# A change to a kernel

A Trainium2 kernel in raw Bass. Each change is traced through the code before it is run; then its result is given, and at the end why.

## The inputs

The reference program's inputs, by name, type and shape:

~~~text
L0_attn_x: float32 [4, 2048, 512]
L0_attn_ln_g: float32 [512]
L0_attn_ln_b: float32 [512]
L0_attn_W_qkv: float32 [512, 1536]
L0_attn_b_qkv: float32 [1536]
L0_attn_W_gate: float32 [512, 512]
L0_attn_b_gate: float32 [512]
L0_attn_W_proj: float32 [512, 512]
L0_attn_b_proj: float32 [512]
L0_ffn_U1: float32 [512, 128]
L0_ffn_V1: float32 [128, 2048]
L0_ffn_b1: float32 [2048]
L0_ffn_U2: float32 [2048, 128]
L0_ffn_V2: float32 [128, 512]
L0_ffn_b2: float32 [512]
~~~

## The kernel

This version passes the check below. Parts that the changes do not touch are left out, as marked.

~~~python
import concourse.bass as bass
from concourse import mybir
from contextlib import ExitStack
F32 = mybir.dt.float32
F32R = mybir.dt.float32r
ALU = mybir.AluOpType
ACT = mybir.ActivationFunctionType
AX = mybir.AxisListType
P = 128
BATCHES = 4
SEQ = 2048
DM = 512
HEAD = 32
DFF = 2048
RANK = 128
KT = DM // P
HPG = P // HEAD
FT = DFF // P
PAIRS = FT // 2
CHUNKS = BATCHES * SEQ // P
POSITIONS = SEQ // P
GROUP = 2 * P
GROUPS = CHUNKS // 2
EPS = 1e-5
NH = DM // HEAD
class Chunk:
    def __init__(self, p, off):
        self.p, self.off = p, off
        self.slot = off % 4
        self.half = off % 2
        m = 4 * p + off if isinstance(p, int) else None
        self.exists = m is None or 0 <= m < CHUNKS
        self.first = m is not None and m < BATCHES
        self.row = (p + off // 4) * P
    def done(self, per=1, i=1):
        return self.p * (4 * per) + (per * self.off + i)
    def dmas(self):
        return self.p * 16 + 16 * (self.off // 4 + 1)
class Group:
    def __init__(self, p, off):
        self.p, self.off = p, off
        g = 2 * p + off if isinstance(p, int) else None
        self.exists = g is None or 0 <= g < GROUPS
    def done(self, per=1, i=1):
        return self.p * (2 * per) + (per * self.off + i)
    def chunk(self, a):
        return Chunk(self.p, 2 * self.off + a)
def wait(eng, sem, value):
    if isinstance(value, int) and value <= 0:
        return
    eng.wait_ge(sem, value)
def is_last(p):
    return isinstance(p, int) and p == POSITIONS
def steps(step):
    for p in range(POSITIONS + 1):
        for b in range(BATCHES):
            step(p, b)
def block_kernel(nc, x, ln_g, ln_b, w_qkv, b_qkv, w_gate, b_gate, w_proj, b_proj,
                 u1, v1, b1, u2, v2, b2, out, carry_dram):
    ctx = ExitStack()
    with ctx:
        def sb(name, shape, dt=F32):
            return ctx.enter_context(nc.sbuf_tensor(name, shape, dt))
        def sb_over(name, over, shape, dt):
            with nc.sbuf_tensor(name, shape, F32) as first:
                pass
            return first, sb(over, shape, dt)
        def sem(name):
            return ctx.enter_context(nc.semaphore(name))
# ... lines 70 to 75 left out
        GATE, KEY, QUERY, VALUE = range(4)
        bias = sb("bias", [P, 4, DM])
# ... lines 78 to 86 left out
        x1s = sb("x1s", [P, 4, DM])
        zs = sb("zs", [P, DM])
        gate = sb("gate", [P, DM])
        keys = sb("keys", [P, 2, DM])
        values = sb("values", [P, 2, DM])
        queries = sb("queries", [P, DM])
# ... lines 93 to 102 left out
        query_t, key_t = sb("query_t", [P, KT, P]), sb("key_t", [P, KT, P])
        ot_hi, ot_lo = sb("ot_hi", [P, KT, P], F32R), sb("ot_lo", [P, KT, P], F32R)
        state_bd = sb("state_bd", [P, 4, KT, P])
        probs = sb("probs", [P, HPG, KT * P])
# ... lines 107 to 109 left out
        h_hi = sb("h_hi", [P, 2, 2 * GROUP], F32R)
        h_full, h_lo = sb_over("h_full", "h_lo", [P, 2, 2 * GROUP], F32R)
        lnb_wide = probs[:, 0, :].rearrange("p (k n) -> p k n", k=KT)
        def bank(name):
            return ctx.enter_context(nc.psum_tensor(name, [P, DM], F32))
        ps_a = bank("ps_a")
        ps_b = bank("ps_b")
        ps_t = bank("ps_t")
        ps_c = bank("ps_c")
        ps_d = bank("ps_d")
        ps_h = [bank("ps_h0"), bank("ps_h1")]
        ps_q = bank("ps_q")
        ps_scores = [ps_c, ps_d, ps_t, ps_a]
        names = """vectors_turned cols_ready stage_hi stage_lo stage_bias consts_pool state_zero
            biases late_biases vectors wide bias_ready
            x_stats x_small z_ready xb_ready tz_done zt_hi_ready zt_ready
            gate_done gate_evac gate_sig gate_scale_ready
            key_done key_steps key_ready key_hi_ready key_lo_ready
            query_done query_steps value_done value_ready
            sums_done den_steps tk_done key_t_ready tq_done query_t_ready
            scores_done probs_ready state_done state_ready ot_done ot_hi_ready ot_ready
            y_done x1_steps x1_small z1_ready x1b_ready tx_done x1t_hi_ready x1t_ready
            p_done pt_hi_ready pt_ready h_done h_full_ready h_hi_ready h_lo_ready
            qacc_done qt_hi_ready qt_ready result_done result_ready carry_in""".split()
        s = {n: sem(n) for n in names}
        x_in = [sem(f"x_in{i}") for i in range(4)]
        stored = [sem(f"stored{i}") for i in range(4)]
        carry_out = [sem(f"carry_out{i}") for i in range(4)]
        stage_in = [sem(f"stage_in{i}") for i in range(6)]
        wq_v = w_qkv.rearrange("(k p) n -> k p n", p=P)
        wg_v = w_gate.rearrange("(k p) n -> k p n", p=P)
        tiles = [(wg_v[k, :, :], wx_hi[:, k, GATE, :], wx_lo[:, k, GATE, :], None, None) for k in range(KT)]
        for group, third in ((KEY, 1), (QUERY, 0), (VALUE, 2)):
            tiles += [(wq_v[k, :, third * DM:(third + 1) * DM], wx_hi[:, k, group, :],
                       wx_lo[:, k, group, :], k, group) for k in range(KT)]
        wp_v = w_proj.rearrange("(k p) n -> k p n", p=P)
        tiles += [(wp_v[k, :, :], wp_hi[:, k, :], wp_lo[:, k, :], None, None) for k in range(KT)]
        flat = "p k n -> p (k n)"
        tiles.append((u1.rearrange("(k p) n -> p k n", p=P), u1_hi[:, :, :].rearrange(flat),
                      u1_lo[:, :, :].rearrange(flat), None, None))
        for i in range(FT // 4):
            four = slice(4 * i, 4 * i + 4)
            tiles.append((v1[:, i * DM:(i + 1) * DM], v1_hi[:, four, :].rearrange(flat),
                          v1_lo[:, four, :].rearrange(flat), None, None))
        for i in range(FT // 4):
            four = slice(4 * i, 4 * i + 4)
            tiles.append((u2[i * DM:(i + 1) * DM, :].rearrange("(k p) n -> p k n", p=P),
                          u2_hi[:, four, :].rearrange(flat), u2_lo[:, four, :].rearrange(flat), None, None))
        tiles.append((v2, v2_hi[:, :], v2_lo[:, :], None, None))
        FIRST = 4 * KT
        early_tiles = range(FIRST, FIRST + 3)
        late_tiles = [range(FIRST + 3, FIRST + 9), range(FIRST + 9, FIRST + 12), range(FIRST + 12, len(tiles))]
        def stage(t):
            i = t % 6
            return x1s[:, i, :] if i < 4 else h_full[:, i - 4, :]
        with_bias = [t for t, tile in enumerate(tiles) if tile[4] is not None]
        bias_order = [KEY, QUERY, VALUE]
        bias_banks = [ps_c, ps_d, ps_h[0]]
        block = ctx.enter_context(nc.Block())
        @block.sync
        def _(sp):
            def load_x(c):
                if not c.exists:
                    return
                wait(sp, s["x1_steps"], Chunk(c.p, c.off - 4).done(3, 1))
                sp.dma_start(xs[:, c.slot, :], x[c.slot, bass.ds(c.row, P), :]).then_inc(x_in[c.slot], 16)
            def store(c):
                sp.wait_ge(s["result_ready"], c.done())
                sp.dma_start(out[c.slot, bass.ds(c.row, P), :], x1s[:, c.slot, :]).then_inc(stored[c.slot], 16)
            at = 0
            for v, k in ((b1, FT), (ln_g, KT), (ln_b, KT)):
                sp.dma_start(vector_rows[at:at + k, :], v.rearrange("(k p) -> k p", p=P))\
                    .then_inc(s["vectors"], 16)
                at += k
            def load_tiles(ts):
                for t in ts:
                    src, slot = tiles[t][0], stage(t)
                    if t >= 6:
                        sp.wait_ge(s["stage_lo"], t - 5)
                        used = sum(w <= t - 6 for w in with_bias)
                        if used:
                            sp.wait_ge(s["stage_bias"], used)
                    dst = slot if len(src.shape) == 2 else slot.rearrange("p (k n) -> p k n", k=src.shape[1])
                    sp.dma_start(dst, src).then_inc(stage_in[t % 6], 16)
            load_x(Chunk(0, 0))
            load_tiles(range(8))
            load_x(Chunk(0, 1))
            load_tiles(range(8, FIRST))
            load_x(Chunk(0, 2))
            load_tiles(range(FIRST, FIRST + 6))
            def step(p, b):
                if isinstance(p, int) and 4 * p + b < 2:
                    load_tiles((range(FIRST + 6, FIRST + 9), range(FIRST + 9, len(tiles)))[b])
                if b % 2:
                    g = Group(p, (b - 5) // 2)
                    for a in range(2):
                        if g.exists:
                            store(g.chunk(a))
                c = Chunk(p, b)
                if c.exists:
                    sp.wait_ge(s["den_steps"], c.done(6, 2))
                    sp.dma_start(carry_dram[c.slot:c.slot + 1, :], key_sums[P - 1:P, :])\
                        .then_inc(carry_out[c.slot], 16)
                after = Chunk(p, b + 1)
                if after.exists and not after.first:
                    sp.wait_ge(carry_out[c.slot], c.dmas())
                    sp.dma_start(key_sums[:, :], carry_dram[after.slot:after.slot + 1, :].broadcast_to([P, DM]))\
                        .then_inc(s["carry_in"], 16)
                load_x(Chunk(p, b + 3))
            steps(step)
            for i in range(4):
                sp.wait_ge(stored[i], 16 * POSITIONS)
                sp.wait_ge(carry_out[i], 16 * POSITIONS)
        @block.gpsimd
        def _(pool):
            E = nc.gpsimd
            E.memset(causal, 1.0).then_inc(s["consts_pool"], 1)
            E.memset(ident[:, :], 0.0).then_inc(s["consts_pool"], 1)
            E.memset(minus_half[:, :], -0.5).then_inc(s["consts_pool"], 1)
            E.memset(eps_col[:, :], EPS).then_inc(s["consts_pool"], 1)
            E.memset(probs[:, 0, :], 1.0).then_inc(s["consts_pool"], 1)
            pool.wait_ge(s["consts_pool"], 5)
            E.affine_select(out=causal_r[:, :], in_=causal, compare_op=ALU.is_ge, fill=0.0, base=0,
                            pattern=[[1, P]], channel_multiplier=-1).then_inc(s["consts_pool"], 1)
            E.affine_select(out=ident[:, :], in_=ident[:, :], compare_op=ALU.not_equal, fill=1.0, base=0,
                            pattern=[[-1, P]], channel_multiplier=1).then_inc(s["consts_pool"], 1)
            pool.wait_ge(s["cols_ready"], 1)
            for k in range(KT):
                E.tensor_scalar(lnb_wide[:, k, :], lnb_wide[:, k, :], lnb_cols[:, k:k + 1], 0.0,
                                ALU.mult, ALU.add).then_inc(s["wide"], 1)
            def tiny(out_, a, b, op, sem_):
                E.tensor_tensor(out_, a, b, op).then_inc(sem_, 1)
# ... lines 242 to 258 left out
            def add_bias(c):
                if c.exists:
                    pool.wait_ge(s["z_ready"], c.done())
                    E.tensor_tensor(xs[:, c.slot, :], xs[:, c.slot, :], bias_proj[:, :], ALU.add)\
                        .then_inc(s["xb_ready"], 1)
            pool.wait_ge(s["consts_pool"], 7)
            small_stats(Chunk(0, 0))
            small_stats(Chunk(0, 1))
            pool.wait_ge(s["late_biases"], 16 * 2)
            add_bias(Chunk(0, 0))
            def h_tail(g, i):
                pool.wait_ge(s["h_hi_ready"], g.done(PAIRS, i + 1))
                E.tensor_tensor(h_lo[:, i % 2, :], h_full[:, i % 2, :], h_hi[:, i % 2, :].bitcast(F32),
                                ALU.subtract).then_inc(s["h_lo_ready"], 1)
            def step(p, b):
                n, c, d = Chunk(p, b), Chunk(p, b - 1), Chunk(p, b - 2)
                ffn = Group(p, (b - 3) // 2) if b % 2 else Group(p, (b - 4) // 2)
                pairs = range(4) if b % 2 else range(4, 8)
                if d.exists:
                    pool.wait_ge(s["z1_ready"], d.done())
                    E.tensor_tensor(x1s[:, d.slot, :], x1s[:, d.slot, :], bias_out[:, :], ALU.add)\
                        .then_inc(s["x1b_ready"], 1)
                if ffn.exists and b % 2 == 0 and not is_last(p):
                    h_tail(ffn, pairs[0])
                if n.exists:
                    eps_wide = eps_col[:, :].broadcast_to([P, DM])
                    pool.wait_ge(s["key_steps"], n.done(3, 3))
                    E.tensor_tensor(keys[:, n.half, :], keys[:, n.half, :], eps_wide, ALU.add)\
                        .then_inc(s["key_ready"], 1)
                if ffn.exists and not is_last(p):
                    if b % 2:
                        h_tail(ffn, pairs[0])
                    h_tail(ffn, pairs[1])
                add_bias(Chunk(p, b + 1))
                if n.exists:
                    pool.wait_ge(s["key_hi_ready"], n.done())
                    E.tensor_tensor(key_lo[:, :], keys[:, n.half, :], key_hi[:, :].bitcast(F32),
                                    ALU.subtract).then_inc(s["key_lo_ready"], 1)
                if ffn.exists and not is_last(p):
                    h_tail(ffn, pairs[2])
                    h_tail(ffn, pairs[3])
                if c.exists:
                    pool.wait_ge(s["x1_steps"], c.done(3, 3))
                    wait(pool, s["z1_ready"], d.done())
                    tiny(small1[:, 0:1], moments1[:, 1:2], eps_col[:, :], ALU.add, s["x1_small"])
                    pool.wait_ge(s["x1_small"], c.done(2, 1))
                    tiny(small1[:, 1:2], small1[:, 0:1], minus_half[:, :], ALU.pow, s["x1_small"])
                small_stats(Chunk(p, b + 2))
            steps(step)
        @block.scalar
        def _(act):
            E = nc.scalar
            act.dma_start(bias[:, GATE, :], b_gate.rearrange("(a n) -> a n", a=1).broadcast_to([P, DM]))\
                .then_inc(s["biases"], 16)
            act.wait_ge(s["vectors_turned"], 1)
            E.activation(cols[:, :], ps_q[:, 0:FT + 2 * KT], ACT.Copy).then_inc(s["cols_ready"], 1)
            act.wait_ge(s["cols_ready"], 1)
            def z_head(c):
                if c.exists:
                    act.wait_ge(s["tz_done"], c.done())
                    E.activation(zt_hi[:, :, :].rearrange(flat), ps_t[:, :], ACT.Copy)\
                        .then_inc(s["zt_hi_ready"], 1)
            def tile_heads(ts):
                for t in ts:
                    _, hi, _, k, _ = tiles[t]
                    act.wait_ge(stage_in[t % 6], 16 * (t // 6 + 1))
                    scale = 1.0 if k is None else g_cols[:, k:k + 1]
                    E.activation(hi, stage(t), ACT.Copy, scale=scale).then_inc(s["stage_hi"], 1)
            tile_heads(range(KT))
            z_head(Chunk(0, 0))
            tile_heads(range(KT, 6))
            b_row = b_qkv.rearrange("(a n) -> a n", a=1)
            for group, third in ((KEY, 1), (QUERY, 0), (VALUE, 2)):
                act.dma_start(bias[:, group, :], b_row[:, third * DM:(third + 1) * DM].broadcast_to([P, DM]))\
                    .then_inc(s["biases"], 16)
            tile_heads(range(6, FIRST))
            act.dma_start(bias_proj[:, :], b_proj.rearrange("(a n) -> a n", a=1).broadcast_to([P, DM]))\
                .then_inc(s["late_biases"], 16)
            act.dma_start(bias_out[:, :], b2.rearrange("(a n) -> a n", a=1).broadcast_to([P, DM]))\
                .then_inc(s["late_biases"], 16)
            def gelu(g, i):
                act.wait_ge(s["h_done"], g.done(PAIRS, i + 1))
                for a in range(2):
                    last = E.activation(h_full[:, i % 2, a * GROUP:(a + 1) * GROUP],
                                        ps_h[i % 2][:, a * GROUP:(a + 1) * GROUP], ACT.Gelu_apprx_tanh,
                                        bias=b1_cols[:, 2 * i + a:2 * i + a + 1])
                last.then_inc(s["h_full_ready"], 1)
            def step(p, b):
                n, c, d = Chunk(p, b), Chunk(p, b - 1), Chunk(p, b - 2)
                ffn = Group(p, (b - 3) // 2) if b % 2 else Group(p, (b - 4) // 2)
                pairs = range(4) if b % 2 else range(4, 8)
                if c.exists:
                    act.wait_ge(s["tq_done"], c.done())
                    E.activation(query_t[:, :, :].rearrange(flat), ps_t[:, :], ACT.Copy)\
                        .then_inc(s["query_t_ready"], 1)
                if n.exists:
                    act.wait_ge(s["gate_evac"], n.done())
                    E.activation(gate[:, :], gate[:, :], ACT.Sigmoid, accum_out=gate_sum[:, :])\
                        .then_inc(s["gate_sig"], 1)
                if isinstance(p, int) and 4 * p + b == 0:
                    tile_heads(early_tiles)
                if d.exists:
                    act.wait_ge(s["tx_done"], d.done())
                    E.activation(x1t_hi[:, :, d.half * P:(d.half + 1) * P],
                                 ps_t[:, :].rearrange("p (k n) -> p k n", k=KT), ACT.Copy)\
                        .then_inc(s["x1t_hi_ready"], 1)
                if c.exists:
                    act.wait_ge(s["tk_done"], c.done())
                    E.activation(key_t[:, :, :].rearrange(flat), ps_t[:, :], ACT.Copy)\
                        .then_inc(s["key_t_ready"], 1)
                if b % 2 and ffn.exists:
                    act.wait_ge(s["p_done"], ffn.done())
                    E.activation(pt_hi[:, :], ps_c[:, 0:GROUP], ACT.Copy).then_inc(s["pt_hi_ready"], 1)
                if ffn.exists and b % 2 == 0:
                    gelu(ffn, pairs[0])
                if ffn.exists and b % 2:
                    gelu(ffn, pairs[0])
                if ffn.exists:
                    gelu(ffn, pairs[1])
                if n.exists:
                    act.wait_ge(s["key_ready"], n.done())
                    E.activation(key_hi[:, :], keys[:, n.half, :], ACT.Copy).then_inc(s["key_hi_ready"], 1)
                if ffn.exists:
                    gelu(ffn, pairs[2])
                if c.exists:
                    act.wait_ge(s["ot_done"], c.done())
                    E.activation(ot_hi[:, :, :].rearrange(flat), ps_b[:, :], ACT.Copy)\
                        .then_inc(s["ot_hi_ready"], 1)
                z_head(Chunk(p, b + 1))
                if ffn.exists:
                    gelu(ffn, pairs[3])
                    if b % 2 == 0:
                        act.wait_ge(s["qacc_done"], ffn.done())
                        E.activation(qt_hi[:, :], ps_q[:, 0:GROUP], ACT.Copy).then_inc(s["qt_hi_ready"], 1)
                if isinstance(p, int) and 4 * p + b < 3:
                    tile_heads(late_tiles[b])
            steps(step)
        @block.vector
        def _(dve):
            E = nc.vector
            def x_stats_wait(c):
                if c.exists:
                    dve.wait_ge(x_in[c.slot], c.dmas())
                    wait(dve, s["x_small"], Chunk(c.p, c.off - 4).done(6, 6))
            def x_stats(c):
                if c.exists:
                    E.bn_stats(stats[:, c.slot, :], xs[:, c.slot, :]).then_inc(s["x_stats"], 1)
            def x_moments(c):
                if c.exists:
                    E.bn_aggr(moments[:, c.slot, :], stats[:, c.slot, :]).then_inc(s["x_stats"], 1)
            def x_norm(c):
                if c.exists:
                    dve.wait_ge(s["x_small"], c.done(6, 2))
                    before = Chunk(c.p, c.off - 3)
                    if before.exists:
                        dve.wait_ge(s["tx_done"], before.done())
                    E.tensor_scalar(zs[:, :], xs[:, c.slot, :], moments[:, c.slot, 0:1], small[:, c.slot, 1:2],
                                    ALU.subtract, ALU.mult).then_inc(s["z_ready"], 1)
            E.memset(state_bd[:, :, :, :].rearrange("p b k n -> p (b k n)"), 0.0).then_inc(s["state_zero"], 1)
            def first_stats(m):
                x_stats_wait(Chunk(0, m))
                x_stats(Chunk(0, m))
                dve.wait_ge(s["x_stats"], 2 * m + 1)
                x_moments(Chunk(0, m))
            first_stats(0)
            x_norm(Chunk(0, 0))
            dve.wait_ge(s["cols_ready"], 1)
            def z_tail(c):
                if c.exists:
                    dve.wait_ge(s["zt_hi_ready"], c.done())
                    E.tensor_tensor(zt_lo[:, :, :].rearrange(flat), ps_t[:, :],
                                    zt_hi[:, :, :].rearrange(flat).bitcast(F32), ALU.subtract)\
                        .then_inc(s["zt_ready"], 1)
            def tile_tails(ts):
                for t in ts:
                    _, hi, lo, k, _ = tiles[t]
                    dve.wait_ge(s["stage_hi"], t + 1)
                    if k is None:
                        E.tensor_tensor(lo, stage(t), hi.bitcast(F32), ALU.subtract)\
                            .then_inc(s["stage_lo"], 1)
                    else:
                        E.scalar_tensor_tensor(out=lo, in0=stage(t), scalar=g_cols[:, k:k + 1],
                                               in1=hi.bitcast(F32), op0=ALU.mult, op1=ALU.subtract)\
                            .then_inc(s["stage_lo"], 1)
            tile_tails(range(KT))
            z_tail(Chunk(0, 0))
            tile_tails(range(KT, 10))
            first_stats(1)
            tile_tails(range(10, FIRST))
            dve.wait_ge(s["biases"], 16 * 4)
            for i, group in enumerate(bias_order):
                dve.wait_ge(s["stage_bias"], KT * (i + 1))
                ps = bias_banks[i]
                E.tensor_tensor(bias[:, group, :], ps[:, :], bias[:, group, :], ALU.add)\
                    .then_inc(s["bias_ready"], 1)
            dve.wait_ge(s["bias_ready"], 3)
            def squared_relu(n, done, chain, ps, group, dst, between=lambda: None):
                dve.wait_ge(done, n.done())
                E.scalar_tensor_tensor(out=dst, in0=ps[:, :], scalar=small[:, n.slot, 4:5],
                                       in1=bias[:, group, :], op0=ALU.mult, op1=ALU.add).then_inc(chain, 1)
                dve.wait_ge(chain, n.done(3, 1))
                E.scalar_tensor_tensor(out=dst, in0=dst, scalar=gate_scale[:, 1:2], in1=gate[:, :],
                                       op0=ALU.mult, op1=ALU.mult).then_inc(chain, 1)
                between()
                dve.wait_ge(chain, n.done(3, 2))
                E.scalar_tensor_tensor(out=dst, in0=dst, scalar=0.0, in1=dst, op0=ALU.max, op1=ALU.mult)\
                    .then_inc(chain, 1)
            def h_head(g, i, tail=False):
                dve.wait_ge(s["h_full_ready"], g.done(PAIRS, i + 1))
                E.tensor_copy(h_hi[:, i % 2, :], h_full[:, i % 2, :]).then_inc(s["h_hi_ready"], 1)
                if tail:
                    dve.wait_ge(s["h_hi_ready"], g.done(PAIRS, i + 1))
                    dve.wait_ge(s["h_lo_ready"], g.done(PAIRS, i))
                    E.tensor_tensor(h_lo[:, i % 2, :], h_full[:, i % 2, :], h_hi[:, i % 2, :].bitcast(F32),
                                    ALU.subtract).then_inc(s["h_lo_ready"], 1)
            def step(p, b):
                n, c, d = Chunk(p, b), Chunk(p, b - 1), Chunk(p, b - 2)
                ffn = Group(p, (b - 3) // 2) if b % 2 else Group(p, (b - 4) // 2)
                pairs = range(4) if b % 2 else range(4, 8)
                finishing = is_last(p)
                def x1t_tail():
                    if d.exists:
                        dve.wait_ge(s["x1t_hi_ready"], d.done())
                        part = slice(d.half * P, (d.half + 1) * P)
                        E.tensor_tensor(x1t_lo[:, :, part], ps_t[:, :].rearrange("p (k n) -> p k n", k=KT),
                                        x1t_hi[:, :, part].bitcast(F32), ALU.subtract).then_inc(s["x1t_ready"], 1)
                if n.exists:
                    dve.wait_ge(s["gate_done"], n.done())
                    E.tensor_tensor(gate[:, :], ps_b[:, :], bias[:, GATE, :], ALU.add)\
                        .then_inc(s["gate_evac"], 1)
                    dve.wait_ge(s["gate_sig"], n.done())
                    E.tensor_scalar(gate_scale[:, 0:1], gate_sum[:, :], 1.0 / DM, EPS, ALU.mult, ALU.add)\
                        .then_inc(s["gate_scale_ready"], 1)
                    dve.wait_ge(s["gate_scale_ready"], n.done(2, 1))
                    E.reciprocal(gate_scale[:, 1:2], gate_scale[:, 0:1]).then_inc(s["gate_scale_ready"], 1)
                    dve.wait_ge(s["gate_scale_ready"], n.done(2, 2))
                    dve.wait_ge(s["x_small"], n.done(6, 6))
                    squared_relu(n, s["key_done"], s["key_steps"], ps_a, KEY, keys[:, n.half, :],
                                 x1t_tail)
                else:
                    x1t_tail()
                if b % 2:
                    g = Group(p, (b - 5) // 2)
                    for a in range(2):
                        if g.exists:
                            r = g.chunk(a)
                            ps = (ps_c, ps_d)[a]
                            dve.wait_ge(s["result_done"], g.done(2, a + 1))
                            dve.wait_ge(s["x1b_ready"], r.done())
                            E.tensor_tensor(x1s[:, r.slot, :], ps[:, :], x1s[:, r.slot, :], ALU.add)\
                                .then_inc(s["result_ready"], 1)
                if n.exists:
                    if c.exists:
                        dve.wait_ge(s["tq_done"], c.done())
                    squared_relu(n, s["query_done"], s["query_steps"], ps_b, QUERY, queries[:, :])
                x_norm(Chunk(p, b + 1))
                if b % 2 and ffn.exists:
                    dve.wait_ge(s["pt_hi_ready"], ffn.done())
                    E.tensor_tensor(pt_lo[:, :], ps_c[:, 0:GROUP], pt_hi[:, :].bitcast(F32), ALU.subtract)\
                        .then_inc(s["pt_ready"], 1)
                if ffn.exists and b % 2 == 0:
                    h_head(ffn, pairs[0], finishing)
                if n.exists:
                    dve.wait_ge(s["value_done"], n.done())
                    E.scalar_tensor_tensor(out=values[:, n.half, :], in0=ps_a[:, :],
                                           scalar=small[:, n.slot, 4:5], in1=bias[:, VALUE, :],
                                           op0=ALU.mult, op1=ALU.add).then_inc(s["value_ready"], 1)
                if isinstance(p, int) and 4 * p + b == 0:
                    tile_tails(early_tiles)
                if ffn.exists:
                    if b % 2:
                        h_head(ffn, pairs[0], finishing)
                    h_head(ffn, pairs[1], finishing)
                if c.exists:
                    dve.wait_ge(s["scores_done"], c.done())
                    for j in range(HPG):
                        E.tensor_tensor(probs[:, j, :].rearrange("p (k t) -> p k t", k=KT),
                                        ps_scores[j][:, :].rearrange("p (k t) -> p k t", k=KT),
                                        causal.unsqueeze(1).broadcast_to([P, KT, P]), ALU.mult)\
# ... lines 538 to 556 left out
                if n.exists:
# ... lines 558 to 563 left out
                    else:
                        dve.wait_ge(s["carry_in"], Chunk(n.p, n.off - 4).done(16, 16))
                        E.tensor_tensor(key_sums[:, :], ps_b[:, :], key_sums[:, :], ALU.add).then_inc(den_steps, 1)
                    dve.wait_ge(den_steps, n.done(6, 1))
                    dve.wait_ge(s["query_steps"], n.done(3, 3))
                    E.scalar_tensor_tensor(out=gate[:, :], in0=queries[:, :], scalar=EPS, in1=key_sums[:, :],
                                           op0=ALU.add, op1=ALU.mult).then_inc(den_steps, 1)
                    dve.wait_ge(den_steps, n.done(6, 2))
                    E.tensor_reduce(den[:, 0, :], gate[:, :].rearrange("p (h d) -> p h d", d=HEAD), AX.X,
                                    ALU.add).then_inc(den_steps, 1)
                    dve.wait_ge(den_steps, n.done(6, 3))
                    E.tensor_scalar(den[:, 1, :], den[:, 0, :], EPS, None, ALU.add).then_inc(den_steps, 1)
                    dve.wait_ge(den_steps, n.done(6, 4))
                    E.reciprocal(den[:, 2, :], den[:, 1, :]).then_inc(den_steps, 1)
                    dve.wait_ge(den_steps, n.done(6, 5))
                    by_head = queries[:, :].rearrange("p (h d) -> p h d", d=HEAD)
                    E.scalar_tensor_tensor(out=by_head, in0=by_head, scalar=EPS,
                                           in1=den[:, 2, :].unsqueeze(2).broadcast_to([P, NH, HEAD]),
                                           op0=ALU.add, op1=ALU.mult).then_inc(den_steps, 1)
                if c.exists:
                    dve.wait_ge(s["y_done"], c.done())
                    dve.wait_ge(s["xb_ready"], c.done())
                    before = Chunk(c.p, c.off - 4)
                    if before.exists:
                        dve.wait_ge(stored[c.slot], before.dmas())
                    E.tensor_tensor(x1s[:, c.slot, :], ps_a[:, :], xs[:, c.slot, :], ALU.add)\
                        .then_inc(s["x1_steps"], 1)
                    dve.wait_ge(s["x1_steps"], c.done(3, 1))
                    E.bn_stats(stats1[:, :], x1s[:, c.slot, :]).then_inc(s["x1_steps"], 1)
                    dve.wait_ge(s["x1_steps"], c.done(3, 2))
                    wait(dve, s["x1_small"], d.done(2, 2))
# ... lines 595 to 619 left out
        def _(pe):
            E = nc.tensor
            def product(ps, weights, moving, start=True, stop=True):
                last = len(weights) - 1
                for i, ((wh, wl), (mh, ml)) in enumerate(zip(weights, moving)):
                    E.matmul(ps, wh, mh, start=start and i == 0, stop=False)
                    E.matmul(ps, wh, ml, start=False, stop=False)
                    mm = E.matmul(ps, wl, mh, start=False, stop=stop and i == last)
                return mm
            def transpose4(src, done):
                for k in range(KT):
                    mm = E.transpose(ps_t[:, k * P:(k + 1) * P], src[:, k * P:(k + 1) * P], ident[:, :])
                mm.then_inc(done, 1)
            def project(group, ps, done):
                product(ps[:, :], [(zt_hi[:, k, :], zt_lo[:, k, :]) for k in range(KT)],
                        [(wx_hi[:, k, group, :], wx_lo[:, k, group, :]) for k in range(KT)]).then_inc(done, 1)
            pe.wait_ge(s["vectors"], 48)
            pe.wait_ge(s["consts_pool"], 7)
            rows = FT + 2 * KT
            E.transpose(ps_q[:, 0:rows], vector_rows, ident[0:rows, 0:rows]).then_inc(s["vectors_turned"], 1)
            def bias_products(i):
                if i == 0:
                    pe.wait_ge(s["wide"], KT)
                for t in with_bias[KT * i:KT * (i + 1)]:
                    k = tiles[t][3]
                    pe.wait_ge(stage_in[t % 6], 16 * (t // 6 + 1))
                    E.matmul(bias_banks[i][:, :], lnb_wide[:, k, :], stage(t), start=k == 0, stop=k == KT - 1)\
                        .then_inc(s["stage_bias"], 1)
            def tz(c):
                if not c.exists:
                    return
                pe.wait_ge(s["z_ready"], c.done())
                before = Chunk(c.p, c.off - 2)
                if before.exists:
                    pe.wait_ge(s["probs_ready"], before.done(HPG, HPG))
                transpose4(zs, s["tz_done"])
            tz(Chunk(0, 0))
            bias_products(0)
            def h_pair(g, i):
                if i == 0:
                    pe.wait_ge(s["pt_ready"], g.done())
                if i >= 2:
                    pe.wait_ge(s["h_full_ready"], g.done(PAIRS, i - 1))
                else:
                    wait(pe, s["h_full_ready"], Group(g.p, g.off - 1).done(PAIRS, PAIRS - 1 + i))
                for a in range(2):
                    j = 2 * i + a
                    mm = product(ps_h[i % 2][:, a * GROUP:(a + 1) * GROUP], [(v1_hi[:, j, :], v1_lo[:, j, :])],
                                 [(pt_hi[:, :], pt_lo[:, :])])
                mm.then_inc(s["h_done"], 1)
            def q_pair(g, i):
                pe.wait_ge(s["h_lo_ready"], g.done(PAIRS, i + 1))
                if i == 0:
                    wait(pe, s["qt_ready"], Group(g.p, g.off - 1).done())
                cols = [slice(a * GROUP, (a + 1) * GROUP) for a in range(2)]
                mm = product(ps_q[:, 0:GROUP], [(u2_hi[:, 2 * i + a, :], u2_lo[:, 2 * i + a, :]) for a in range(2)],
                             [(h_hi[:, i % 2, q], h_lo[:, i % 2, q]) for q in cols],
                             start=i == 0, stop=i == PAIRS - 1)
                if i == PAIRS - 1:
                    mm.then_inc(s["qacc_done"], 1)
            def step(p, b):
                n, c, d = Chunk(p, b), Chunk(p, b - 1), Chunk(p, b - 2)
                ffn = Group(p, (b - 3) // 2) if b % 2 else Group(p, (b - 4) // 2)
                result = Group(p, (b - 5) // 2) if b % 2 else None
                pairs = range(4) if b % 2 else range(4, 8)
                if n.exists:
                    pe.wait_ge(s["zt_ready"], n.done())
                    if c.exists:
                        pe.wait_ge(s["den_steps"], c.done(6, 1))
                    else:
                        bias_products(1)
                        pe.wait_ge(s["stage_lo"], KT)
                    project(GATE, ps_b, s["gate_done"])
                    if not c.exists:
                        bias_products(2)
                        pe.wait_ge(s["stage_lo"], 2 * KT)
                if c.exists:
                    pe.wait_ge(s["den_steps"], c.done(6, 6))
                    if n.exists:
                        pe.wait_ge(s["zt_ready"], n.done())
                    else:
                        pe.wait_ge(s["probs_ready"], d.done(HPG, HPG))
                    transpose4(queries, s["tq_done"])
                if n.exists:
                    if d.exists:
                        pe.wait_ge(s["x1_steps"], d.done(3, 1))
                    project(KEY, ps_a, s["key_done"])
                    if not c.exists:
                        pe.wait_ge(s["stage_lo"], FIRST)
                if d.exists:
                    pe.wait_ge(s["z1_ready"], d.done())
                    if c.exists:
                        pe.wait_ge(s["query_t_ready"], c.done())
                    else:
                        pe.wait_ge(s["probs_ready"], d.done(HPG, HPG))
                    transpose4(zs, s["tx_done"])
                if result is not None and result.exists:
                    pe.wait_ge(s["qt_ready"], result.done())
                    for a in range(2):
                        cols = slice(a * P, (a + 1) * P)
                        ps = (ps_c, ps_d)[a]
                        before = d if d.exists else Chunk(0, CHUNKS - 1)
                        if a:
                            pe.wait_ge(s["probs_ready"], before.done(HPG, 2))
                        else:
                            pe.wait_ge(s["state_ready"], before.done())
                        product(ps[:, :], [(qt_hi[:, cols], qt_lo[:, cols])], [(v2_hi[:, :], v2_lo[:, :])])\
                            .then_inc(s["result_done"], 1)
# ... lines 728 to 730 left out
                if c.exists:
# ... lines 732 to 735 left out
                    pe.wait_ge(s["key_ready"], c.done())
                    transpose4(keys[:, c.half, :], s["tk_done"])
                if b % 2 and ffn.exists:
                    if isinstance(p, int) and p == 0:
                        pe.wait_ge(s["stage_lo"], len(tiles))
                    pe.wait_ge(s["x1t_ready"], d.done())
                    pe.wait_ge(s["state_ready"], d.done())
                    if result.exists:
                        pe.wait_ge(s["result_ready"], result.chunk(0).done())
                    product(ps_c[:, 0:GROUP], [(u1_hi[:, k, :], u1_lo[:, k, :]) for k in range(KT)],
                            [(x1t_hi[:, k, :], x1t_lo[:, k, :]) for k in range(KT)]).then_inc(s["p_done"], 1)
                if ffn.exists and b % 2 == 0:
                    h_pair(ffn, pairs[0])
                if n.exists:
                    pe.wait_ge(s["key_steps"], n.done(3, 1))
                    project(VALUE, ps_a, s["value_done"])
                if ffn.exists and b % 2:
                    h_pair(ffn, pairs[0])
                if ffn.exists:
                    h_pair(ffn, pairs[1])
                if c.exists:
                    if n.exists:
                        pe.wait_ge(s["query_steps"], n.done(3, 1))
                    else:
                        pe.wait_ge(s["den_steps"], c.done(6, 1))
                    if not c.first:
                        pe.wait_ge(s["state_ready"], Chunk(c.p, c.off - 4).done())
                    if not c.first:
# ... lines 764 to 771 left out
                    if d.exists:
                        pe.wait_ge(s["state_ready"], d.done())
                        pe.wait_ge(s["probs_ready"], d.done(HPG, HPG))
                    if n.exists:
                        pe.wait_ge(s["value_ready"], n.done())
# ... lines 777 to 788 left out
                if c.exists:
                    pe.wait_ge(s["value_ready"], c.done())
                    pe.wait_ge(s["probs_ready"], c.done(HPG, 1))
                    for ft in range(KT):
                        cols = slice(ft * P, (ft + 1) * P)
# ... lines 794 to 798 left out
                if c.exists:
                    pe.wait_ge(s["probs_ready"], c.done(HPG, HPG))
                    for ft in range(KT):
                        for j in range(HPG):
# ... lines 803 to 820 left out
                if c.exists:
                    if c.first:
                        pe.wait_ge(s["stage_lo"], FIRST + KT)
                    pe.wait_ge(s["ot_ready"], c.done())
                    if n.exists:
# ... lines 826 to 833 left out
_INS = ['L0_attn_x', 'L0_attn_ln_g', 'L0_attn_ln_b', 'L0_attn_W_qkv', 'L0_attn_b_qkv', 'L0_attn_W_gate',
        'L0_attn_b_gate', 'L0_attn_W_proj', 'L0_attn_b_proj', 'L0_ffn_U1', 'L0_ffn_V1', 'L0_ffn_b1',
        'L0_ffn_U2', 'L0_ffn_V2', 'L0_ffn_b2']
def kernel(**inputs):
# ... lines 838 to 843 left out
    for name in _INS:
        a = _np.ascontiguousarray(inputs[name])
        arrays[name] = a
        args.append(nc.dram_tensor(name, a.shape, _mybir.dt.from_np(a.dtype), kind="ExternalInput").ap())
    out = nc.dram_tensor("out", (BATCHES, SEQ, DM), _mybir.dt.float32, kind="ExternalOutput").ap()
    carry_dram = nc.dram_tensor("carry_rows", (BATCHES, DM), _mybir.dt.float32, kind="Internal").ap()
# ... lines 850 to 853 left out
~~~

## The check

Each version is built for the chip and then run in the instruction-level simulator with its race detector on. The run must end, and the outputs must be finite and agree with the reference within bounds. A version can fail by a data race, a semaphore race, a deadlock, NaN or inf, wrong values, a read of memory that it has not written, or a refusal by the build. The simulator fills memory that was never written with NaN and refuses most reads of bytes that still belong to an earlier tile.

## Change 1, to the kernel above

~~~diff
--- before.py
+++ after.py
@@ -120,7 +120,7 @@
         ps_h = [bank("ps_h0"), bank("ps_h1")]
         ps_q = bank("ps_q")
         ps_scores = [ps_c, ps_d, ps_t, ps_a]
-        names = """vectors_turned cols_ready stage_hi stage_lo stage_bias consts_pool state_zero
+        names = """gate_bias vectors_turned cols_ready stage_hi stage_lo stage_bias consts_pool state_zero
             biases late_biases vectors wide bias_ready
             x_stats x_small z_ready xb_ready tz_done zt_hi_ready zt_ready
             gate_done gate_evac gate_sig gate_scale_ready
@@ -135,7 +135,7 @@
         x_in = [sem(f"x_in{i}") for i in range(4)]
         stored = [sem(f"stored{i}") for i in range(4)]
         carry_out = [sem(f"carry_out{i}") for i in range(4)]
-        stage_in = [sem(f"stage_in{i}") for i in range(6)]
+        stage_in = [sem(f"stage_in{i}") for i in range(4 * KT)]
         wq_v = w_qkv.rearrange("(k p) n -> k p n", p=P)
         wg_v = w_gate.rearrange("(k p) n -> k p n", p=P)
         tiles = [(wg_v[k, :, :], wx_hi[:, k, GATE, :], wx_lo[:, k, GATE, :], None, None) for k in range(KT)]
@@ -159,9 +159,17 @@
         FIRST = 4 * KT
         early_tiles = range(FIRST, FIRST + 3)
         late_tiles = [range(FIRST + 3, FIRST + 9), range(FIRST + 9, FIRST + 12), range(FIRST + 12, len(tiles))]
+        RING = 6
+        stages = [x1s[:, i, :] for i in range(4)] + [h_full[:, i, :] for i in range(2)]
+        stages += [keys[:, i, :] for i in range(2)] + [queries[:, :]]
+        stages += [probs[:, i, :] for i in range(1, HPG)] + [values[:, i, :] for i in range(2)]
+        stages += [t_[:, :, :].rearrange(flat) for t_ in (query_t, key_t)]
+        def stage_of(t):
+            return t if t < FIRST else t % RING
         def stage(t):
-            i = t % 6
-            return x1s[:, i, :] if i < 4 else h_full[:, i - 4, :]
+            return stages[stage_of(t)]
+        def tile_landed(eng, t):
+            eng.wait_ge(stage_in[stage_of(t)], 16 if t < FIRST else 16 * ((t - FIRST) // RING + 2))
         with_bias = [t for t, tile in enumerate(tiles) if tile[4] is not None]
         bias_order = [KEY, QUERY, VALUE]
         bias_banks = [ps_c, ps_d, ps_h[0]]
@@ -184,17 +192,18 @@
             def load_tiles(ts):
                 for t in ts:
                     src, slot = tiles[t][0], stage(t)
-                    if t >= 6:
-                        sp.wait_ge(s["stage_lo"], t - 5)
-                        used = sum(w <= t - 6 for w in with_bias)
+                    if t >= FIRST:
+                        before = t % RING if t < FIRST + RING else t - RING
+                        sp.wait_ge(s["stage_lo"], before + 1)
+                        used = sum(w <= before for w in with_bias)
                         if used:
                             sp.wait_ge(s["stage_bias"], used)
                     dst = slot if len(src.shape) == 2 else slot.rearrange("p (k n) -> p k n", k=src.shape[1])
-                    sp.dma_start(dst, src).then_inc(stage_in[t % 6], 16)
+                    sp.dma_start(dst, src).then_inc(stage_in[stage_of(t)], 16)
             load_x(Chunk(0, 0))
-            load_tiles(range(8))
+            load_tiles(range(2 * KT))
             load_x(Chunk(0, 1))
-            load_tiles(range(8, FIRST))
+            load_tiles(range(2 * KT, FIRST))
             load_x(Chunk(0, 2))
             load_tiles(range(FIRST, FIRST + 6))
             def step(p, b):
@@ -309,7 +318,7 @@
         def _(act):
             E = nc.scalar
             act.dma_start(bias[:, GATE, :], b_gate.rearrange("(a n) -> a n", a=1).broadcast_to([P, DM]))\
-                .then_inc(s["biases"], 16)
+                .then_inc(s["gate_bias"], 16)
             act.wait_ge(s["vectors_turned"], 1)
             E.activation(cols[:, :], ps_q[:, 0:FT + 2 * KT], ACT.Copy).then_inc(s["cols_ready"], 1)
             act.wait_ge(s["cols_ready"], 1)
@@ -321,17 +330,17 @@
             def tile_heads(ts):
                 for t in ts:
                     _, hi, _, k, _ = tiles[t]
-                    act.wait_ge(stage_in[t % 6], 16 * (t // 6 + 1))
+                    tile_landed(act, t)
                     scale = 1.0 if k is None else g_cols[:, k:k + 1]
                     E.activation(hi, stage(t), ACT.Copy, scale=scale).then_inc(s["stage_hi"], 1)
             tile_heads(range(KT))
             z_head(Chunk(0, 0))
-            tile_heads(range(KT, 6))
+            tile_heads(range(KT, 2 * KT))
             b_row = b_qkv.rearrange("(a n) -> a n", a=1)
             for group, third in ((KEY, 1), (QUERY, 0), (VALUE, 2)):
                 act.dma_start(bias[:, group, :], b_row[:, third * DM:(third + 1) * DM].broadcast_to([P, DM]))\
                     .then_inc(s["biases"], 16)
-            tile_heads(range(6, FIRST))
+            tile_heads(range(2 * KT, FIRST))
             act.dma_start(bias_proj[:, :], b_proj.rearrange("(a n) -> a n", a=1).broadcast_to([P, DM]))\
                 .then_inc(s["late_biases"], 16)
             act.dma_start(bias_out[:, :], b2.rearrange("(a n) -> a n", a=1).broadcast_to([P, DM]))\
@@ -445,13 +454,12 @@
             tile_tails(range(KT, 10))
             first_stats(1)
             tile_tails(range(10, FIRST))
-            dve.wait_ge(s["biases"], 16 * 4)
-            for i, group in enumerate(bias_order):
+            def add_rows(i):
+                dve.wait_ge(s["biases"], 16 * 3)
                 dve.wait_ge(s["stage_bias"], KT * (i + 1))
-                ps = bias_banks[i]
-                E.tensor_tensor(bias[:, group, :], ps[:, :], bias[:, group, :], ALU.add)\
-                    .then_inc(s["bias_ready"], 1)
-            dve.wait_ge(s["bias_ready"], 3)
+                mine = bias[:, bias_order[i], :]
+                E.tensor_tensor(mine, bias_banks[i][:, :], mine, ALU.add).then_inc(s["bias_ready"], 1)
+                dve.wait_ge(s["bias_ready"], i + 1)
             def squared_relu(n, done, chain, ps, group, dst, between=lambda: None):
                 dve.wait_ge(done, n.done())
                 E.scalar_tensor_tensor(out=dst, in0=ps[:, :], scalar=small[:, n.slot, 4:5],
@@ -484,6 +492,8 @@
                                         x1t_hi[:, :, part].bitcast(F32), ALU.subtract).then_inc(s["x1t_ready"], 1)
                 if n.exists:
                     dve.wait_ge(s["gate_done"], n.done())
+                    if not c.exists:
+                        dve.wait_ge(s["gate_bias"], 16)
                     E.tensor_tensor(gate[:, :], ps_b[:, :], bias[:, GATE, :], ALU.add)\
                         .then_inc(s["gate_evac"], 1)
                     dve.wait_ge(s["gate_sig"], n.done())
@@ -493,6 +503,8 @@
                     E.reciprocal(gate_scale[:, 1:2], gate_scale[:, 0:1]).then_inc(s["gate_scale_ready"], 1)
                     dve.wait_ge(s["gate_scale_ready"], n.done(2, 2))
                     dve.wait_ge(s["x_small"], n.done(6, 6))
+                    if not c.exists:
+                        add_rows(0)
                     squared_relu(n, s["key_done"], s["key_steps"], ps_a, KEY, keys[:, n.half, :],
                                  x1t_tail)
                 else:
@@ -510,6 +522,8 @@
                 if n.exists:
                     if c.exists:
                         dve.wait_ge(s["tq_done"], c.done())
+                    else:
+                        add_rows(1)
                     squared_relu(n, s["query_done"], s["query_steps"], ps_b, QUERY, queries[:, :])
                 x_norm(Chunk(p, b + 1))
                 if b % 2 and ffn.exists:
@@ -519,6 +533,8 @@
                 if ffn.exists and b % 2 == 0:
                     h_head(ffn, pairs[0], finishing)
                 if n.exists:
+                    if not c.exists:
+                        add_rows(2)
                     dve.wait_ge(s["value_done"], n.done())
                     E.scalar_tensor_tensor(out=values[:, n.half, :], in0=ps_a[:, :],
                                            scalar=small[:, n.slot, 4:5], in1=bias[:, VALUE, :],
@@ -642,7 +658,7 @@
                     pe.wait_ge(s["wide"], KT)
                 for t in with_bias[KT * i:KT * (i + 1)]:
                     k = tiles[t][3]
-                    pe.wait_ge(stage_in[t % 6], 16 * (t // 6 + 1))
+                    tile_landed(pe, t)
                     E.matmul(bias_banks[i][:, :], lnb_wide[:, k, :], stage(t), start=k == 0, stop=k == KT - 1)\
                         .then_inc(s["stage_bias"], 1)
             def tz(c):
@@ -654,7 +670,6 @@
                     pe.wait_ge(s["probs_ready"], before.done(HPG, HPG))
                 transpose4(zs, s["tz_done"])
             tz(Chunk(0, 0))
-            bias_products(0)
             def h_pair(g, i):
                 if i == 0:
                     pe.wait_ge(s["pt_ready"], g.done())
@@ -687,11 +702,10 @@
                     if c.exists:
                         pe.wait_ge(s["den_steps"], c.done(6, 1))
                     else:
-                        bias_products(1)
                         pe.wait_ge(s["stage_lo"], KT)
                     project(GATE, ps_b, s["gate_done"])
                     if not c.exists:
-                        bias_products(2)
+                        bias_products(0)
                         pe.wait_ge(s["stage_lo"], 2 * KT)
                 if c.exists:
                     pe.wait_ge(s["den_steps"], c.done(6, 6))
@@ -705,7 +719,8 @@
                         pe.wait_ge(s["x1_steps"], d.done(3, 1))
                     project(KEY, ps_a, s["key_done"])
                     if not c.exists:
-                        pe.wait_ge(s["stage_lo"], FIRST)
+                        bias_products(1)
+                        pe.wait_ge(s["stage_lo"], 3 * KT)
                 if d.exists:
                     pe.wait_ge(s["z1_ready"], d.done())
                     if c.exists:
@@ -747,6 +762,9 @@
                 if ffn.exists and b % 2 == 0:
                     h_pair(ffn, pairs[0])
                 if n.exists:
+                    if not c.exists:
+                        bias_products(2)
+                        pe.wait_ge(s["stage_lo"], FIRST)
                     pe.wait_ge(s["key_steps"], n.done(3, 1))
                     project(VALUE, ps_a, s["value_done"])
                 if ffn.exists and b % 2:
~~~

### Trace

1. Hunks in order.
 - `names` gains `gate_bias`.
 - `stage_in` grows from 6 to 16 semaphores.
 - `stages` lists 16 staging views, with `stage_of` and `tile_landed`.
 - `load_tiles` waits only for t >= 16.
 - The GATE bias DMA moves to `gate_bias`.
 - `tile_heads` and `bias_products` use `tile_landed`; the head ranges split at 8.
 - The DVE bias loop becomes `add_rows(i)`, called in step(0,0) before KEY, QUERY and VALUE; a `gate_bias` wait is added.
 - On PE, `bias_products(0/1/2)` move to after GATE, after KEY and before VALUE (banks ps_c, ps_d, ps_h0), with `stage_lo` thresholds 8, 12, 16.

2. Stage map. x1s gives 0-3, h_full 4-5, keys 6-7, queries 8, probs[1..3] 9-11, values 12-13, query_t 14, key_t 15. That is 16 entries, matching `FIRST` = 16. Each view is [P, 512] F32; query_t and key_t are [P,4,128], flattened by `flat`, which is defined earlier. Tiles 0-15 have 2-D sources, so `dst = slot` has the right shape. No SBUF is added.

3. Semaphore count. `names` holds 67, the x_in, stored and carry_out groups add 12, and stage_in adds 16, for 95 in all. The Trainium skill's overview gives 256 per NeuronCore, of which some are reserved; there is room.

4. Do reloads overwrite a live tile? t=16 has slot 16%6=4 and before=4: it waits `stage_lo` >= 5 and `used`=1. t=17 has slot 5, `stage_lo` >= 6 and used=2. t=18..21 take slots 0-3 with before 0..3, GATE tiles that PE never reads, so used=0 is right. t=22 has before=16, slot 4, `stage_lo` >= 17 and used=12. t=29 has before=23, slot 5. The `stage_lo` count also covers the ACT head, since each tail waits `stage_hi` >= t+1. No reload is early.

5. Do the landing counts match? Slot 4 receives tiles 4, 16, 22, 28: values 16, 32, 48, 64. `tile_landed` gives 16 for tile 4, then 16*(0+2)=32, 16*(1+2)=48 and 16*(2+2)=64. Tile 21 in slot 3 gives 32, tile 27 gives 48. Slots 6-15 are used once, at 16.

6. Can two in-flight DMAs mix on one semaphore, the hazard the Trainium skill's DMA page describes? PE waits for tile 4 on stage_in[4] >= 16, and tile 16 is issued only after `stage_bias` >= 1, which the tile 4 matmul posts after that wait. Tile 17 likewise needs `stage_bias` >= 2. ACT's wait is ordered through `stage_lo`. No increment is loose.

7. Bias DMAs. `biases` now receives only three DMAs, 48 in total, and `add_rows` waits `16 * 3`, the full count. GATE's row has its own semaphore, waited at 16 before the first `bias[:, GATE, :]` read; later reads follow on DVE. Had the GATE row stayed on `biases`, 48 would have been ambiguous; it does not.

8. The first kernel writes over each new stage.
 - keys[0] (tile 6): the KEY `squared_relu` follows `add_rows(0)`, which waits `stage_bias` >= 4, so the matmuls of tiles 4-7 are done. `key_done` follows PE's `stage_lo` >= 8, so head and tail are done. keys[1] (tile 7) is first written in step(0,1).
 - queries (tile 8): `add_rows(1)` waits 8, covering tiles 8-11. The tail precedes it through `stage_lo`, up to 12 before QUERY is projected; the projection line is left out.
 - values[0] (tile 12): `add_rows(2)` waits 12, and `value_done` follows `stage_lo` >= 16. values[1] comes a step later.
 - probs[1..3] (tiles 9-11): written at chunk 0's scores in step(0,1), after `stage_bias` >= 12 on the same DVE.
 - query_t (tile 14): ACT writes it after `tq_done` >= 1; PE reached that after `den_steps` 6 of chunk 0, which is after `add_rows(2)` on DVE. key_t (tile 15) waits `tk_done`, later still.

9. `lnb_wide` is probs[:, 0, :], now read later, by `bias_products(2)` inside step(0,0). Is it overwritten first? The first probs[0] write is in DVE step(0,1), after `add_rows(2)` waited for all 12 matmuls. Pool's scaling is covered by `wide` >= 4 in `bias_products(0)`.

10. Banks. ps_c, ps_d and ps_h0 are filled in step(0,0). Chunk 0's scores on PE come after `query_steps` n.done(3,1) for chunk 1, hence after all `add_rows`. ps_h0's first `h_pair` waits `pt_ready`, in step(0,3). While DVE reads ps_c in `add_rows(0)`, PE may write ps_a, ps_b, ps_d or ps_h0: other banks. `start=k == 0` opens each group, k running 0..3, and no second group opens in those banks meanwhile.

11. Weights. KEY is projected after `stage_lo` >= 8 (tiles 4-7), QUERY after 12 (tiles 8-11), VALUE after 16. The relaxed threshold names exactly the group read next.

12. Does anything wait in a circle? SP issues tiles 0-15 with no wait. ACT heads 0-3 run, then `z_head` needs `tz_done`, which PE posts after `z_ready`; DVE posts that before its tails. Heads 4-15 follow. DVE completes 16 tails and `first_stats(1)`. PE: `stage_lo` 4, GATE, products 0, KEY, products 1, QUERY, products 2 (all tiles landed), then `key_steps` >= 1. DVE's first KEY step needs `stage_bias` 4, `biases` 48 (ACT issues those after head 7), `x_small` and `gate_sig`. None depends on products 1 or 2.

13. The early tiles. SP's tile 16 needs `stage_bias` 1, given inside PE step(0,0). ACT runs `tile_heads(early_tiles)` after the gate sigmoid, and DVE takes those tails after VALUE. SP step(0,0) issues tiles 22-24, needing `stage_lo` up to 19 (those tails) and `stage_bias` 12. Tiles 25-29 need up to 24, fed by `late_tiles[0]` heads 19-24; the matching DVE tails are in left-out lines. No circle appears.

14. Calls of `add_rows` happen only with `n.exists and not c.exists`: p=0, b=0. At p=16 `n.exists` is false. `dve.wait_ge(s["bias_ready"], i + 1)` orders each in-place sum before its read. Operands are one PSUM and one SBUF input, legal on VectorE.

15. Left-out definitions: `vector_rows`, `causal` and the `small_stats` scratch. If one aliased queries, values, probs[1..3], query_t or key_t, the unguarded loads 6-15 would clash. No printed line shows such an alias.

16. Weighing. Every printed count and order closes. The riskiest new access is the late read of `lnb_wide` and of tiles 12-15 in `bias_products(2)`, closed by `dve.wait_ge(s["stage_bias"], KT * (i + 1))` at i=2, before values, probs, query_t and key_t are rewritten. What remains is an unseen alias. The forecast is a pass.

Verdict before the run: it passes the check (chance of passing: 85 in 100).

### Result

The version passed the check. It also gave the right result on a Trainium2 chip.

## Why change 1 passed

A near version failed with a data race:

~~~text
RaceCondition: Single-core race (core 0)
WRITE(x1s) without proper synchronization with prior op WRITE(x1s) that updates stage_in0 to 64, but this WRITE only waited on stage_in0 >= 48. The prior op is SDMA packets on HWDGE queue of SP (qSPDynamicHW) engines 0,1,2,3,4,5,6,7,8,9,10,11,12,13,14,15 (#36 on engine 0).
Prior Instruction I-111 :  SP DMACopy wait:S[stage_bias]>=12 out=[dt.float32@x1s_set:[[2048, 128], [128, 4], [1, 128]]] in=[dt.float32@L0_ffn_U2_set+196608:[[128, 128], [16384, 4], [1, 128]]] queue=qSPDynamicHW mode=Copy oob_is_err=True cce_op=AluOpType.bypass single_packet=False ant_dge_precooked=True  update:S[stage_in0]+=16
[cut]
~~~

From that version to this one:

~~~diff
--- before.py
+++ after.py
@@ -166,5 +166,5 @@
         stages += [t_[:, :, :].rearrange(flat) for t_ in (query_t, key_t)]
         def stage_of(t):
-            return t if t < FIRST else (t - FIRST) % RING
+            return t if t < FIRST else t % RING
         def stage(t):
             return stages[stage_of(t)]
@@ -194,5 +194,5 @@
                     src, slot = tiles[t][0], stage(t)
                     if t >= FIRST:
-                        before = max(t - FIRST if t < FIRST + RING else t - RING, 0)
+                        before = t % RING if t < FIRST + RING else t - RING
                         sp.wait_ge(s["stage_lo"], before + 1)
                         used = sum(w <= before for w in with_bias)
~~~

The easiest place to break is the handover of the `x1s` rows from staging slots to chunk results. DVE writes `x1s[:, c.slot, :]` for chunk 0 in step(0,1) and for chunk 1 in step(0,2). The write waits on `y_done`, `xb_ready` and, for later chunks, `stored`, but on no `stage_in`. So the slot map, together with the step in which each tile is consumed, has to keep the last loads away.

`return t if t < FIRST else t % RING` gives slot 0 tiles 0, 18 and 24. Slots 1, 2 and 3 end with tiles 25, 26 and 27, and tiles 28 and 29 go to `h_full`. ACT takes heads 19 to 24 at the end of step(0,0), 25 to 27 in step(0,1), and 28 and 29 in step(0,2). The matching DVE tails are left out, but likely follow the same split. The first gelu into `h_full` is in step(0,3).

The near version used `(t - FIRST) % RING`. Slot 0 then took tiles 16, 22 and 28, with counts 32, 48 and 64. I-111 reads `U2` at +196608 = 3 * 512 * 128, which is tile 28, and raises stage_in0 to 64. The later write had waited only for 48, tile 22. It is not named; likely it is chunk 0's `x1s` sum. The rule, that a write must be ordered after the DMA filling those bytes, comes from the message.

The trace in hindsight. The forecast was right. Steps 4 and 5 recount correctly: reload waits of 5, 6, 1 to 4 and 17, and landing counts up to 64. The deciding check is missing, however: step 8 covers only "each new stage", so the first chunk writes over `x1s` and `h_full` were never set against tiles 24 to 29. Step 16's "Every printed count and order closes" is therefore wider than what was tested.

Steps 8, 13 and 15 rest partly on left-out lines: the QUERY projection, the late DVE tails and possible aliases. The simulator pass reports no clash from an alias or a late tail there, and the separate chip run gave the right result.

To carry over. When a staging ring borrows buffers that the kernel later fills itself, list the last tile in each slot and check that it is consumed before the kernel's first own write there. Do this also for slots that were already in the ring whenever the slot formula is rewritten.
